# Copying the on-chip transposed projection weights out of PSUM in the prologue of a raw-semaphore macaron block (MoE FFN, SSM mixer, MoE FFN)

A Trainium2 kernel in raw Bass, reviewed for correctness before it was run.

## The reference

~~~python
import numpy as np
import jax
import jax.numpy as jnp
def _softmax(x, axis=-1):
    return jax.nn.softmax(x, axis=axis)
def _gelu(x):
    return jax.nn.gelu(x, approximate=True)
def _silu(x):
    return jax.nn.silu(x)
def _sigmoid(x):
    return jax.nn.sigmoid(x)
def _layernorm(x, axis=-1, eps=1e-05):
    m = jnp.mean(x, axis=axis, keepdims=True)
    v = jnp.var(x, axis=axis, keepdims=True)
    return (x - m) / jnp.sqrt(v + eps)
def _scatter_add(tgt, idx, src, axis=0):
    return tgt.at[idx].add(src)
def _segment_sum(src, seg, n):
    return jax.ops.segment_sum(src, seg, n)
kernel_name = 'mk_macaron_d1_jaxref_r8_79d78f'
def setup_inputs(seed: int=0):
    np.random.seed(seed)
    _w = jnp.asarray
    def _L0_attn_setup():
        import jax, jax.numpy as jnp
        import numpy as np
        LN_EPS = 1e-05
        def _linear(x, w, b):
            return x @ w.T + b
        def _layernorm(x, g, b):
            mu = jnp.mean(x, axis=-1, keepdims=True)
            var = jnp.var(x, axis=-1, keepdims=True)
            return (x - mu) * jax.lax.rsqrt(var + LN_EPS) * g + b
        def _depthwise_conv1d(x, w):
            xc = jnp.swapaxes(x, 1, 2)
            y = jax.lax.conv_general_dilated(xc, w, window_strides=(1,), padding=[(1, 1)], dimension_numbers=('NCH', 'OIH', 'NCH'), feature_group_count=w.shape[0])
            return jnp.swapaxes(y, 1, 2)
        def _ssm(x, A, B, C):
            bsz = x.shape[0]
            h0 = jnp.zeros((bsz, A.shape[0]), dtype=x.dtype)
            def step(h, xt):
                h = h @ A.T + xt @ B.T
                return (h, h @ C.T)
            _, ys = jax.lax.scan(step, h0, jnp.swapaxes(x, 0, 1))
            return jnp.swapaxes(ys, 0, 1)
        key = jax.random.key(seed)
        d_model, d_state, expand = (128, 64, 2)
        B, S = (4, 256)
        ks = jax.random.split(key, 16)
        sm = 1.0 / np.sqrt(d_model)
        inp = {'x': jax.random.normal(ks[0], (B, S, d_model), jnp.float32), 'w1_w': jax.random.normal(ks[1], (d_model, d_model), jnp.float32) * sm, 'w1_b': jnp.zeros((d_model,), jnp.float32), 'v1_w': jax.random.normal(ks[2], (d_model, d_model), jnp.float32) * sm, 'v1_b': jnp.zeros((d_model,), jnp.float32), 'w2_w': jax.random.normal(ks[3], (d_model, d_model), jnp.float32) * sm, 'w2_b': jnp.zeros((d_model,), jnp.float32), 'conv_w': jax.random.normal(ks[4], (d_model, 1, 3), jnp.float32) * (1.0 / np.sqrt(3.0)), 'A': jax.random.normal(ks[5], (d_state, d_state), jnp.float32) * 0.05, 'Bm': jax.random.normal(ks[6], (d_state, d_model), jnp.float32) * sm, 'Cm': jax.random.normal(ks[7], (d_model, d_state), jnp.float32) * (1.0 / np.sqrt(d_state)), 'ln1_g': jnp.ones((d_model,), jnp.float32), 'ln1_b': jnp.zeros((d_model,), jnp.float32), 'ln2_g': jnp.ones((d_model,), jnp.float32), 'ln2_b': jnp.zeros((d_model,), jnp.float32), 'ff1_w': jax.random.normal(ks[8], (expand * d_model, d_model), jnp.float32) * sm, 'ff1_b': jnp.zeros((expand * d_model,), jnp.float32), 'ff2_w': jax.random.normal(ks[9], (d_model, expand * d_model), jnp.float32) * (1.0 / np.sqrt(expand * d_model)), 'ff2_b': jnp.zeros((d_model,), jnp.float32)}
        return inp
    _L0_attn_in = _L0_attn_setup()
    def _L0_ffn_setup():
        import jax, jax.numpy as jnp
        import numpy as np
        B, S, DIM = (4, 256, 128)
        E, K, HID = (8, 2, 512)
        key = jax.random.key(seed)
        ks = jax.random.split(key, 8)
        init = lambda k, sh: jax.random.normal(k, sh, jnp.float32) * 0.02
        return {'x': jax.random.normal(ks[0], (B, S, DIM), jnp.float32), 'gate_w': init(ks[1], (DIM, E)), 'gate_b': jnp.zeros((E,), jnp.float32), 'w1': init(ks[2], (E, DIM, HID)), 'b1': jnp.zeros((E, HID), jnp.float32), 'w2': init(ks[3], (E, HID, DIM)), 'b2': jnp.zeros((E, DIM), jnp.float32), 'ws1': init(ks[4], (DIM, HID)), 'bs1': jnp.zeros((HID,), jnp.float32), 'ws2': init(ks[5], (HID, DIM)), 'bs2': jnp.zeros((DIM,), jnp.float32)}
    _L0_ffn_in = _L0_ffn_setup()
    _d = {'L0_attn_x': _L0_attn_in['x'], 'L0_attn_w1_w': _L0_attn_in['w1_w'], 'L0_attn_w1_b': _L0_attn_in['w1_b'], 'L0_attn_v1_w': _L0_attn_in['v1_w'], 'L0_attn_v1_b': _L0_attn_in['v1_b'], 'L0_attn_w2_w': _L0_attn_in['w2_w'], 'L0_attn_w2_b': _L0_attn_in['w2_b'], 'L0_attn_conv_w': _L0_attn_in['conv_w'], 'L0_attn_A': _L0_attn_in['A'], 'L0_attn_Bm': _L0_attn_in['Bm'], 'L0_attn_Cm': _L0_attn_in['Cm'], 'L0_attn_ln1_g': _L0_attn_in['ln1_g'], 'L0_attn_ln1_b': _L0_attn_in['ln1_b'], 'L0_attn_ln2_g': _L0_attn_in['ln2_g'], 'L0_attn_ln2_b': _L0_attn_in['ln2_b'], 'L0_attn_ff1_w': _L0_attn_in['ff1_w'], 'L0_attn_ff1_b': _L0_attn_in['ff1_b'], 'L0_attn_ff2_w': _L0_attn_in['ff2_w'], 'L0_attn_ff2_b': _L0_attn_in['ff2_b'], 'L0_ffn_gate_w': _L0_ffn_in['gate_w'], 'L0_ffn_gate_b': _L0_ffn_in['gate_b'], 'L0_ffn_w1': _L0_ffn_in['w1'], 'L0_ffn_b1': _L0_ffn_in['b1'], 'L0_ffn_w2': _L0_ffn_in['w2'], 'L0_ffn_b2': _L0_ffn_in['b2'], 'L0_ffn_ws1': _L0_ffn_in['ws1'], 'L0_ffn_bs1': _L0_ffn_in['bs1'], 'L0_ffn_ws2': _L0_ffn_in['ws2'], 'L0_ffn_bs2': _L0_ffn_in['bs2']}
    _x0 = _d['L0_attn_x']
    _d['L0_attn_x'] = jax.random.normal(jax.random.fold_in(jax.random.key(seed), 1), (8, 512, 128), dtype=_x0.dtype)
    del _x0
    return _d
def reference(L0_attn_x, L0_attn_w1_w, L0_attn_w1_b, L0_attn_v1_w, L0_attn_v1_b, L0_attn_w2_w, L0_attn_w2_b, L0_attn_conv_w, L0_attn_A, L0_attn_Bm, L0_attn_Cm, L0_attn_ln1_g, L0_attn_ln1_b, L0_attn_ln2_g, L0_attn_ln2_b, L0_attn_ff1_w, L0_attn_ff1_b, L0_attn_ff2_w, L0_attn_ff2_b, L0_ffn_gate_w, L0_ffn_gate_b, L0_ffn_w1, L0_ffn_b1, L0_ffn_w2, L0_ffn_b2, L0_ffn_ws1, L0_ffn_bs1, L0_ffn_ws2, L0_ffn_bs2):
    def _L0_attn_ref(x, w1_w, w1_b, v1_w, v1_b, w2_w, w2_b, conv_w, A, Bm, Cm, ln1_g, ln1_b, ln2_g, ln2_b, ff1_w, ff1_b, ff2_w, ff2_b):
        import jax, jax.numpy as jnp
        import numpy as np
        LN_EPS = 1e-05
        def _linear(x, w, b):
            return x @ w.T + b
        def _layernorm(x, g, b):
            mu = jnp.mean(x, axis=-1, keepdims=True)
            var = jnp.var(x, axis=-1, keepdims=True)
            return (x - mu) * jax.lax.rsqrt(var + LN_EPS) * g + b
        def _depthwise_conv1d(x, w):
            xc = jnp.swapaxes(x, 1, 2)
            y = jax.lax.conv_general_dilated(xc, w, window_strides=(1,), padding=[(1, 1)], dimension_numbers=('NCH', 'OIH', 'NCH'), feature_group_count=w.shape[0])
            return jnp.swapaxes(y, 1, 2)
        def _ssm(x, A, B, C):
            bsz = x.shape[0]
            h0 = jnp.zeros((bsz, A.shape[0]), dtype=x.dtype)
            def step(h, xt):
                h = h @ A.T + xt @ B.T
                return (h, h @ C.T)
            _, ys = jax.lax.scan(step, h0, jnp.swapaxes(x, 0, 1))
            return jnp.swapaxes(ys, 0, 1)
        residual = x
        h = _layernorm(x, ln1_g, ln1_b)
        x1 = _linear(h, w1_w, w1_b)
        xc = jax.nn.silu(_depthwise_conv1d(x1, conv_w))
        x_ssm = _ssm(xc, A, Bm, Cm)
        v = jax.nn.silu(_linear(h, v1_w, v1_b))
        h = _linear(x_ssm * v, w2_w, w2_b)
        x = h + residual
        residual = x
        h = _layernorm(x, ln2_g, ln2_b)
        h = _linear(jax.nn.gelu(_linear(h, ff1_w, ff1_b), approximate=False), ff2_w, ff2_b)
        return h + residual
    def _L0_ffn_ref(x, gate_w, gate_b, w1, b1, w2, b2, ws1, bs1, ws2, bs2):
        import jax, jax.numpy as jnp
        import numpy as np
        B, S, DIM = (4, 256, 128)
        E, K, HID = (8, 2, 512)
        orig_shape = x.shape
        xf = x.reshape(-1, DIM)
        logits = xf @ gate_w + gate_b
        top_w, top_i = jax.lax.top_k(logits, K)
        gw = jax.nn.softmax(top_w, axis=-1).astype(xf.dtype)
        combine = (gw[:, :, None] * jax.nn.one_hot(top_i, E, dtype=xf.dtype)).sum(axis=1)
        out = jnp.zeros_like(xf)
        for e in range(E):
            h = jax.nn.gelu(xf @ w1[e] + b1[e], approximate=False)
            out = out + combine[:, e:e + 1] * (h @ w2[e] + b2[e])
        shared = jax.nn.gelu(xf @ ws1 + bs1, approximate=False) @ ws2 + bs2
        return (out + shared).reshape(orig_shape)
    x = L0_attn_x
    x = x + 0.5 * _L0_ffn_ref(_layernorm(x, axis=-1), L0_ffn_gate_w, L0_ffn_gate_b, L0_ffn_w1, L0_ffn_b1, L0_ffn_w2, L0_ffn_b2, L0_ffn_ws1, L0_ffn_bs1, L0_ffn_ws2, L0_ffn_bs2)
    x = x + _L0_attn_ref(_layernorm(x, axis=-1), L0_attn_w1_w, L0_attn_w1_b, L0_attn_v1_w, L0_attn_v1_b, L0_attn_w2_w, L0_attn_w2_b, L0_attn_conv_w, L0_attn_A, L0_attn_Bm, L0_attn_Cm, L0_attn_ln1_g, L0_attn_ln1_b, L0_attn_ln2_g, L0_attn_ln2_b, L0_attn_ff1_w, L0_attn_ff1_b, L0_attn_ff2_w, L0_attn_ff2_b)
    x = x + 0.5 * _L0_ffn_ref(_layernorm(x, axis=-1), L0_ffn_gate_w, L0_ffn_gate_b, L0_ffn_w1, L0_ffn_b1, L0_ffn_w2, L0_ffn_b2, L0_ffn_ws1, L0_ffn_bs1, L0_ffn_ws2, L0_ffn_bs2)
    return x
_drawn_inputs = setup_inputs
def setup_inputs(seed=0):
    import zlib
    import numpy as np
    out = dict(_drawn_inputs(seed))
    spreads = {'L0_attn_w1_b': (0.0, 0.31),
     'L0_attn_v1_b': (0.0, 0.331),
     'L0_attn_w2_b': (0.0, 0.1),
     'L0_attn_ln1_g': (1.0, 0.2),
     'L0_attn_ln1_b': (0.0, 0.1),
     'L0_attn_ln2_g': (1.0, 0.2),
     'L0_attn_ln2_b': (0.0, 0.1),
     'L0_attn_ff1_b': (0.0, 0.1),
     'L0_attn_ff2_b': (0.0, 0.1),
     'L0_ffn_gate_b': (0.0, 0.1),
     'L0_ffn_b1': (0.0, 0.678),
     'L0_ffn_b2': (0.0, 0.1),
     'L0_ffn_bs1': (0.0, 0.501),
     'L0_ffn_bs2': (0.0, 0.1)}
    factors = {}
    for name, (base, spread) in spreads.items():
        noise = np.random.default_rng([zlib.crc32(name.encode()), seed]).standard_normal(out[name].shape)
        drawn = base * np.exp(spread * noise) if base else spread * noise
        out[name] = jnp.asarray(drawn.astype(out[name].dtype))
    for name, factor in factors.items():
        out[name] = (out[name] * factor).astype(out[name].dtype)
    return out
~~~

## The kernel before

This version read memory that it had not written, or went out of bounds:

~~~text
RuntimeError: Attempt to read data for psum tensor H1 (id: 2) accessed memory that's partially uninitialized
~~~

~~~python
from contextlib import ExitStack
import numpy as np
import concourse.bass as bass
from concourse import mybir
F32 = mybir.dt.float32
F32R = mybir.dt.float32r
ALU = mybir.AluOpType
ACT = mybir.ActivationFunctionType
AX = mybir.AxisListType
P = 128
TW = 512
SUB = TW // P
EPS = 1e-5
NEG = -3.0e38
CH = 16
def macaron_kernel(nc, x, w1_w, w1_b, v1_w, v1_b, w2_w, w2_b, conv_w, A, Bm, Cm, ln1_g, ln1_b, ln2_g, ln2_b,
                   ff1_w, ff1_b, ff2_w, ff2_b, gate_w, gate_b, ew1, eb1, ew2, eb2, sw1, sb1, sw2, sb2, out):
    NB, TS, D = x.shape
    E, _, HID = ew1.shape
    HC = HID // P
    NT = NB * TS // TW
    NS = NT * SUB
    NST = A.shape[0]
    HB = NT // 2
    assert D == P and TS == TW and NST * 2 == P and E * (NS // 2) == P
    x_view = x.rearrange("b (s p) d -> p (b s) d", p=P)
    out_view = out.rearrange("b (s p) d -> p (b s) d", p=P)
    cols, n_rows, row_loads = {}, 0, []
    for name, ap, n in (("b1", sb1.rearrange("(c p) -> c p", p=P), HC), ("eb1", eb1.rearrange("e (c p) -> (e c) p", p=P), E * HC),
                        ("b2", sb2, 1), ("eb2", eb2, E), ("w1_b", w1_b, 1),
                        ("v1_b", v1_b, 1), ("w2_b", w2_b, 1), ("ln1_g", ln1_g, 1), ("ln1_b", ln1_b, 1),
                        ("ln2_g", ln2_g, 1), ("ln2_b", ln2_b, 1), ("ff1_b", ff1_b.rearrange("(c p) -> c p", p=P), 2),
                        ("ff2_b", ff2_b, 1)):
        if len(ap.shape) == 1:
            ap = ap.rearrange("(a p) -> a p", a=1)
        cols[name] = n_rows
        row_loads.append((n_rows, n, ap))
        n_rows += n
    comb_dram = [nc.dram_tensor(f"comb{f}_dram", (NS, E, P), F32).ap() for f in range(2)]
    with ExitStack() as ctx:
        def sb(name, shape, dt=F32):
            return ctx.enter_context(nc.sbuf_tensor(name, shape, dt))
        def sem(name):
            return ctx.enter_context(nc.semaphore(name))
        x_tok = sb("x_tok", [P, NS, D])
        acc = sb("acc", [P, NT * TW])
        res_tok = acc[:, :].rearrange("p (s d) -> p s d", d=D)
        xhi = sb("xhi", [P, NT * TW], F32R)
        xlo = sb("xlo", [P, NT * TW], F32R)
        combB = sb("combB", [P, 2, NT * TW])
        hf = sb("hf", [P, 2, HC, TW])
        hhi = sb("hhi", [P, 2, HC, TW], F32R)
        hlo = sb("hlo", [P, 2, HC, TW], F32R)
        wraw = sb("wraw", [P, 2, 2, HC * P])
        whi = sb("whi", [P, 2, 2, HC * P], F32R)
        wlo = sb("wlo", [P, 2, 2, HC * P], F32R)
        nrm = sb("nrm", [P, 2, SUB, P])
        nrmT = nrm[:, :, :, :].rearrange("p v s d -> p v (s d)")
        tmp = sb("tmp", [P, 2, TW])
        xf, ob = tmp, tmp
        stats = sb("stats", [P, NS, 6])
        mean = sb("mean", [P, NS])
        lnt = sb("lnt", [P, 5, NS])
        ve = sb("ve", [P, NS])
        rstd = sb("rstd", [P, NS])
        neghalf = sb("neghalf", [P, NS])
        rank = sb("rank", [P, E])
        gb = sb("gb", [P, E])
        gw = sb("gw", [P, E])
        r_ = {k: sb(f"rt_{k}", [P, NS, E]) for k in ("lg", "a", "b", "sel1", "sel2", "comb")}
        r1 = {k: sb(f"r1_{k}", [P, NS]) for k in ("m1", "m2", "k1", "k2", "d", "ex", "s", "wa", "wb")}
        cT = sb("cT", [P, 2, P])
        ident = sb("ident", [P, P])
        rows = sb("rows", [P, P])
        colv = sb("colv", [P, n_rows])
        cw = sb("cw", [P, 3])
        x1p = sb("x1p", [P, 2, TW + 2])
        wT = sb("wT", [P, 9, P])
        pw = sb("pw", [P, 9, P])
        pwT = sb("pwT", [P, 9, P])
        H = [ctx.enter_context(nc.psum_tensor(f"H{c}", [P, TW], F32)) for c in range(HC)]
        Y = [ctx.enter_context(nc.psum_tensor(f"Y{c}", [P, TW], F32)) for c in range(2)]
        T = [ctx.enter_context(nc.psum_tensor(f"T{c}", [P, TW], F32)) for c in range(2)]
        def col(name, k=0):
            return colv[:, cols[name] + k:cols[name] + k + 1]
        s_x = sem("x_loaded")
        s_ld = sem("constants_loaded")
        s_zero = sem("constants_zeroed")
        s_abd = sem("A_blocks_loaded")
        s_id = sem("ident_ready")
        s_wT = sem("weights_transposed")
        s_wc = sem("weights_ready")
        s_pp = sem("power_squared")
        s_pw = sem("power_ready")
        s_out = sem("out_stored")
        s_own = sem("held")
        s_chain = sem("vector_chain")
        chain = [0]
        def link(ins):
            chain[0] += 1
            ins.then_inc(s_chain, 1)
            nc.vector.wait_ge(s_chain, chain[0])
        def need(eng, s, v):
            if not isinstance(v, int) or v > 0:
                eng.wait_ge(s, v)
        def hold(eng, s, v):
            if not isinstance(v, int) or v > 0:
                eng.wait_ge(s, v)
                eng.sem_inc(s_own, 1)
        def pairs(eng, body):
            body(0)
            with eng.Fori(1, NT // 2) as j:
                body(j)
        LN = [{n: sem(f"ln{k}_{n}") for n in ("stats", "aggr", "var", "rstd")} for k in range(5)]
        FN = ["nrm", "nrmT", "xf", "xhi", "xlo", "gates", "lg", "d", "ex", "comb", "combT", "cT", "cst", "wl0",
              "wl1", "cl0", "cl1", "hip", "w", "zero", "h", "gelu", "hhi", "split", "y", "yv", "acc", "ob", "obT", "xd"]
        FS = [{n: sem(f"ffn{f}_{n}") for n in FN} for f in range(2)]
        GN = ["res", "nrm", "nrmT", "hT", "p1", "pv", "x1e", "vs", "c1", "c2", "cv", "xc", "pu", "ue", "sp", "sd", "hs", "py",
              "gm", "pw", "oe", "oT", "rd"]
        G = {n: sem(f"attn_{n}") for n in GN}
        KN = ["nrm", "nrmT", "hT", "f1", "ge", "f2", "oe", "oT", "xr", "xd"]
        K = {n: sem(f"ff_{n}") for n in KN}
        def slot(t):
            return bass.ds(t * SUB, SUB)
        def tile(t):
            return bass.ds(t * TW, TW)
        def ln_stats(src, k):
            S = LN[k]
            with nc.vector.Fori(0, NT) as t:
                for s in range(SUB):
                    nc.vector.bn_stats(stats[:, t * SUB + s, :], src[:, t * SUB + s, :]).then_inc(S["stats"], 1)
            nc.vector.wait_ge(S["stats"], NS)
            TT, TS = nc.vector.tensor_tensor, nc.vector.tensor_scalar
            TT(lnt[:, 0], stats[:, :, 1], stats[:, :, 4], ALU.add).then_inc(S["aggr"], 1)
            TT(lnt[:, 1], stats[:, :, 1], stats[:, :, 4], ALU.subtract).then_inc(S["aggr"], 1)
            TT(lnt[:, 2], stats[:, :, 2], stats[:, :, 5], ALU.add).then_inc(S["aggr"], 1)
            nc.vector.wait_ge(S["aggr"], 2)
            TS(mean[:], lnt[:, 0], 0.5, None, ALU.mult).then_inc(S["aggr"], 1)
            TT(lnt[:, 3], lnt[:, 1], lnt[:, 1], ALU.mult).then_inc(S["aggr"], 1)
            nc.vector.wait_ge(S["aggr"], 3)
            TS(lnt[:, 4], lnt[:, 2], 1.0 / D, EPS, ALU.mult, ALU.add).then_inc(S["aggr"], 1)
            nc.vector.wait_ge(S["aggr"], 6)
            nc.vector.scalar_tensor_tensor(ve[:], lnt[:, 3], 0.25, lnt[:, 4], ALU.mult,
                                           ALU.add).then_inc(S["var"], 1)
        def ln_rstd(k):
            nc.gpsimd.wait_ge(LN[k]["var"], 1)
            nc.gpsimd.tensor_tensor(rstd[:], ve[:], neghalf[:], ALU.pow).then_inc(LN[k]["rstd"], 1)
        def normalise(dst, src, t, done):
            for s in range(SUB):
                i = t * SUB + s
                ins = nc.vector.tensor_scalar(dst[:, s, :], src[:, i, :], mean[:, bass.ds(i, 1)],
                                              rstd[:, bass.ds(i, 1)], ALU.subtract, ALU.mult)
            ins.then_inc(done, 1)
        def transpose_tile(bank, src, done):
            for s in range(SUB):
                ins = nc.tensor.transpose(bank[:, s * P:(s + 1) * P], src(s), ident[:])
            ins.then_inc(done, 1)
        NE = E + 1
        def ffn_sp(f):
            sp, S = nc.sync, FS[f]
            def load_w(n, par, a, b):
                need(sp, S["w"], n - 1)
                sp.dma_start(wraw[:, par, 0, :], a).then_inc(S[f"wl{par}"], 16)
                sp.dma_start(wraw[:, par, 1, :].rearrange("p (c d) -> p c d", d=D), b).then_inc(S[f"wl{par}"], 16)
            def load_comb(n, par):
                need(sp, S["yv"], (n - 1) * NT)
                src = comb_dram[f][:, bass.ds(n - 1, 1), :].rearrange("s e p -> e s p").to_broadcast([P, NS, P])
                sp.dma_start(combB[:, par, :].rearrange("q (s p) -> q s p", p=P), src).then_inc(S[f"cl{par}"], 16)
            def expert_w(n, par):
                load_w(n, par, ew1[bass.ds(n - 1, 1)].rearrange("a d h -> (a d) h"),
                       ew2[bass.ds(n - 1, 1)].rearrange("a (c p) d -> p (a c) d", p=P))
            if f:
                sp.wait_ge(FS[0]["w"], NE)
            load_w(0, 0, sw1, sw2.rearrange("(c p) d -> p c d", p=P))
            expert_w(1, 1)
            for h in range(2):
                sp.wait_ge(S["cT"], h + 1)
                sp.dma_start(comb_dram[f][h * (NS // 2):(h + 1) * (NS // 2)].rearrange("s e p -> (s e) p"),
                             cT[:, h, :]).then_inc(S["cst"], 16)
            sp.wait_ge(S["cst"], 32)
            if f:
                sp.wait_ge(K["xd"], NT)
            load_comb(1, 1)
            expert_w(2, 0)
            load_comb(2, 0)
            with sp.Fori(1, E // 2) as i:
                for u in (1, 0):
                    n = i * 2 + (2 - u)
                    expert_w(n, u)
                    load_comb(n, u)
        def ffn_pool(f):
            pool, S = nc.gpsimd, FS[f]
            if f:
                pool.wait_ge(K["xd"], NT)
            pool.memset(combB[:, 0, :], 1.0).then_inc(S["zero"], 1)
            pool.memset(acc[:], 0.0).then_inc(S["zero"], 1)
            ln_rstd(4 * f)
            def split_w(n, par, k):
                hold(pool, S[f"wl{par}"], 32 * (k + 1))
                hold(pool, S["y"], (n - 1) * NT)
                nc.gpsimd.tensor_copy(whi[:, par], wraw[:, par]).then_inc(S["hip"], 1)
                pool.wait_ge(S["hip"], n + 1)
                nc.gpsimd.tensor_tensor(wlo[:, par], wraw[:, par], whi[:, par].bitcast(F32),
                                        ALU.subtract).then_inc(S["w"], 1)
            split_w(0, 0, 0)
            def lo_pair(j):
                for v in range(2):
                    t = j * 2 + v
                    pool.wait_ge(S["xhi"], t + 1)
                    nc.gpsimd.tensor_tensor(xlo[:, tile(t)], xf[:, v], xhi[:, tile(t)].bitcast(F32),
                                            ALU.subtract).then_inc(S["xlo"], 1)
            pairs(pool, lo_pair)
            def add(n, j):
                for v in range(2):
                    t = j * 2 + v
                    g = n * NT + t
                    pool.wait_ge(S["yv"], g + 1)
                    if isinstance(n, int) and n == 0:
                        pool.wait_ge(S["zero"], 2)
                    else:
                        pool.wait_ge(S["acc"], g - NT + 1)
                    nc.gpsimd.tensor_tensor(acc[:, tile(t)], acc[:, tile(t)], tmp[:, v],
                                            ALU.add).then_inc(S["acc"], 1)
            def adds(n):
                with pool.Fori(0, NT // 2) as j:
                    add(n, j)
            split_w(1, 1, 0)
            adds(0)
            with pool.Fori(0, E // 2 - 1) as i:
                split_w(i * 2 + 2, 0, i + 1)
                adds(i * 2 + 1)
                split_w(i * 2 + 3, 1, i + 1)
                adds(i * 2 + 2)
            split_w(NE - 1, 0, E // 2)
            adds(NE - 2)
            adds(NE - 1)
        def experts(eng, expert):
            expert(0, 0)
            with eng.Fori(0, E // 2) as i:
                expert(i * 2 + 1, 1)
                expert(i * 2 + 2, 0)
        def ffn_act(f):
            act, S = nc.scalar, FS[f]
            def pair(j):
                for v in range(2):
                    t = j * 2 + v
                    act.wait_ge(S["nrmT"], t + 1)
                    need(act, S["gates"], t - 1)
                    need(act, S["xlo"], t - 1)
                    nc.scalar.activation(xf[:, v], T[v][:], ACT.Copy).then_inc(S["xf"], 1)
                    nc.scalar.activation(xhi[:, tile(t)], T[v][:], ACT.Copy).then_inc(S["xhi"], 1)
            pairs(act, pair)
            act.wait_ge(S["d"], 1)
            nc.scalar.activation(r1["ex"][:], r1["d"][:], ACT.Exp).then_inc(S["ex"], 1)
            for h in range(2):
                act.wait_ge(S["combT"], h + 1)
                nc.scalar.activation(cT[:, h], T[h][:, 0:P], ACT.Copy).then_inc(S["cT"], 1)
            def gelu(n, t, v):
                g = n * NT + t
                need(act, S["split"], g - 1)
                for c in range(HC):
                    hold(act, S["h"], g * HC + c + 1)
                    b = colv[:, bass.ds(n * HC + (cols["b1"] + c), 1)]
                    nc.scalar.activation(hf[:, v, c], H[c][:], ACT.Gelu, bias=b).then_inc(S["gelu"], 1)
            def expert(n, par):
                gelu(n, 0, 0)
                gelu(n, 1, 1)
                with act.Fori(1, NT // 2) as j:
                    for v in range(2):
                        gelu(n, j * 2 + v, v)
            experts(act, expert)
            def back(j):
                for v in range(2):
                    t = j * 2 + v
                    hold(act, S["acc"], (NE - 1) * NT + t + 1)
                    hold(act, S["obT"], t - 1)
                    nc.scalar.activation(nrmT[:, v], acc[:, tile(t)], ACT.Copy, scale=0.5).then_inc(S["ob"], 1)
            pairs(act, back)
        def ffn_dve(f):
            dve, S = nc.vector, FS[f]
            if f == 0:
                dve.wait_ge(s_x, 16 * NT)
            else:
                dve.wait_ge(K["xd"], NT)
            ln_stats(x_tok, 4 * f)
            dve.wait_ge(LN[4 * f]["rstd"], 1)
            def pair(j):
                for v in range(2):
                    need(dve, S["nrmT"], j * 2 + v - 1)
                    normalise(nrm[:, v], x_tok, j * 2 + v, S["nrm"])
            pairs(dve, pair)
            dve.wait_ge(S["gates"], NT)
            dve.wait_ge(s_ld, 16 * N_LD)
            ex3 = lambda a: a[:].unsqueeze(2).to_broadcast([P, NS, E])
            tok3 = lambda a: a[:].unsqueeze(1).to_broadcast([P, NS, E])
            lg, ta, tb, s1, s2, comb = (r_[k] for k in ("lg", "a", "b", "sel1", "sel2", "comb"))
            TT, TR, STT = nc.vector.tensor_tensor, nc.vector.tensor_reduce, nc.vector.scalar_tensor_tensor
            link(TT(lg[:], Y[0][:, 0:NS * E].rearrange("p (s e) -> p s e", e=E), tok3(gb), ALU.add))
            dve.sem_inc(S["lg"], 1)
            def pick(src, m, key, sel):
                link(TR(m[:], src[:], AX.X, ALU.max))
                link(TT(ta[:], src[:], ex3(m), ALU.is_equal))
                link(TT(tb[:], ta[:], tok3(rank), ALU.mult))
                link(TR(key[:], tb[:], AX.X, ALU.max))
                link(TT(sel[:], tok3(rank), ex3(key), ALU.is_equal))
            pick(lg, r1["m1"], r1["k1"], s1)
            link(nc.vector.tensor_scalar(ta[:], s1[:], -1.0, 1.0, ALU.mult, ALU.add))
            link(TT(tb[:], lg[:], ta[:], ALU.mult))
            link(STT(lg[:], s1[:], NEG, tb[:], ALU.mult, ALU.add))
            pick(lg, r1["m2"], r1["k2"], s2)
            TT(r1["d"][:], r1["m2"][:], r1["m1"][:], ALU.subtract).then_inc(S["d"], 1)
            dve.wait_ge(S["ex"], 1)
            link(nc.vector.tensor_scalar_add(r1["s"][:], r1["ex"][:], 1.0))
            link(nc.vector.reciprocal(r1["wa"][:], r1["s"][:]))
            link(TT(r1["wb"][:], r1["ex"][:], r1["wa"][:], ALU.mult))
            link(TT(ta[:], s1[:], ex3(r1["wa"]), ALU.mult))
            link(TT(tb[:], s2[:], ex3(r1["wb"]), ALU.mult))
            TT(comb[:], ta[:], tb[:], ALU.add).then_inc(S["comb"], 1)
            def split(n, t, v):
                g = n * NT + t
                need(dve, S["y"], g - 1)
                for q in range(2):
                    cs = slice(q * HC // 2, (q + 1) * HC // 2)
                    dve.wait_ge(S["gelu"], g * HC + (q + 1) * HC // 2)
                    nc.vector.tensor_copy(hhi[:, v, cs], hf[:, v, cs]).then_inc(S["hhi"], 1)
                for q in range(2):
                    cs = slice(q * HC // 2, (q + 1) * HC // 2)
                    dve.wait_ge(S["hhi"], g * 2 + q + 1)
                    ins = TT(hlo[:, v, cs], hf[:, v, cs], hhi[:, v, cs].bitcast(F32), ALU.subtract)
                ins.then_inc(S["split"], 1)
            def weigh(n, t, v, par):
                g = n * NT + t
                dve.wait_ge(S["y"], g + 1)
                need(dve, S["acc"], g - 1)
                b = colv[:, bass.ds(n + cols["b2"], 1)]
                STT(tmp[:, v], Y[v][:], b, combB[:, par, tile(t)], ALU.add, ALU.mult).then_inc(S["yv"], 1)
            def expert(n, par):
                split(n, 0, 0)
                if not (isinstance(n, int) and n == 0):
                    weigh(n - 1, NT - 1, 1, 1 - par)
                if isinstance(n, int):
                    dve.wait_ge(S["zero"], 2)
                elif par:
                    dve.wait_ge(S["cl1"], (n + 1) * 8)
                else:
                    dve.wait_ge(S["cl0"], n * 8)
                split(n, 1, 1)
                weigh(n, 0, 0, par)
                with dve.Fori(1, NT // 2) as j:
                    split(n, j * 2, 0)
                    weigh(n, j * 2 - 1, 1, par)
                    split(n, j * 2 + 1, 1)
                    weigh(n, j * 2, 0, par)
            experts(dve, expert)
            weigh(NE - 1, NT - 1, 1, 0)
            def back(j):
                for v in range(2):
                    t = j * 2 + v
                    dve.wait_ge(S["obT"], t + 1)
                    xs = x_tok[:, slot(t), :]
                    TT(xs, xs, T[v][:].rearrange("p (s d) -> p s d", d=D), ALU.add).then_inc(S["xd"], 1)
            pairs(dve, back)
        def ffn_pe(f):
            pe, S = nc.tensor, FS[f]
            def pair(j):
                for v in range(2):
                    t = j * 2 + v
                    pe.wait_ge(S["nrm"], t + 1)
                    need(pe, S["xhi"], t - 1)
                    transpose_tile(T[v], lambda s: nrm[:, v, s, :], S["nrmT"])
                for v in range(2):
                    t = j * 2 + v
                    pe.wait_ge(S["xf"], t + 1)
                    for s in range(SUB):
                        ins = nc.tensor.matmul(Y[0][:, bass.ds((t * SUB + s) * E, E)], xf[:, v, s * P:(s + 1) * P],
                                               gw[:], start=True, stop=True)
                    ins.then_inc(S["gates"], 1)
            pairs(pe, pair)
            pe.wait_ge(S["xhi"], NT)
            def up(n, t, par):
                g = n * NT + t
                if isinstance(n, int):
                    pe.wait_ge(S["xlo"], t + 1)
                for c in range(HC):
                    need(pe, S["gelu"], (g - 1) * HC + c + 1)
                    ws = slice(c * P, (c + 1) * P)
                    nc.tensor.matmul(H[c][:], whi[:, par, 0, ws], xhi[:, tile(t)], start=True, stop=False)
                    nc.tensor.matmul(H[c][:], whi[:, par, 0, ws], xlo[:, tile(t)], start=False, stop=False)
                    nc.tensor.matmul(H[c][:], wlo[:, par, 0, ws], xhi[:, tile(t)], start=False,
                                     stop=True).then_inc(S["h"], 1)
            def down(n, t, v, par):
                g = n * NT + t
                pe.wait_ge(S["split"], g + 1)
                need(pe, S["yv"], g - 1)
                for c in range(HC):
                    ws = slice(c * P, (c + 1) * P)
                    nc.tensor.matmul(Y[v][:], whi[:, par, 1, ws], hhi[:, v, c], start=c == 0, stop=False)
                    nc.tensor.matmul(Y[v][:], whi[:, par, 1, ws], hlo[:, v, c], start=False, stop=False)
                    ins = nc.tensor.matmul(Y[v][:], wlo[:, par, 1, ws], hhi[:, v, c], start=False, stop=c == HC - 1)
                ins.then_inc(S["y"], 1)
            def expert(n, par):
                pe.wait_ge(S["w"], n + 1)
                up(n, 0, par)
                if not (isinstance(n, int) and n == 0):
                    down(n - 1, NT - 1, 1, 1 - par)
                else:
                    pe.wait_ge(S["lg"], 1)
                    pe.wait_ge(S["comb"], 1)
                    for h in range(2):
                        cs = r_["comb"][:, h * (NS // 2):(h + 1) * (NS // 2), :].rearrange("p s e -> p (s e)")
                        nc.tensor.transpose(T[h][:, 0:P], cs, ident[:]).then_inc(S["combT"], 1)
                up(n, 1, par)
                down(n, 0, 0, par)
                with pe.Fori(1, NT // 2) as j:
                    up(n, j * 2, par)
                    down(n, j * 2 - 1, 1, par)
                    up(n, j * 2 + 1, par)
                    down(n, j * 2, 0, par)
            experts(pe, expert)
            down(NE - 1, NT - 1, 1, 0)
            pe.wait_ge(S["cT"], 2)
            def back(j):
                for v in range(2):
                    t = j * 2 + v
                    pe.wait_ge(S["ob"], t + 1)
                    need(pe, S["xd"], t - 1)
                    transpose_tile(T[v], lambda s: nrm[:, v, s, :], S["obT"])
            pairs(pe, back)
        v_all = combB[:, 0, :]
        V = combB[:, 1, 0:HB * TW].rearrange("p (b t) -> p b t", t=TW)
        hT, cvb, xcb = hf[:, :, 0], hf[:, :, 1], hf[:, :, 2]
        hst = hf[:, 0, 3]
        BANKS = H
        def at(j, h):
            return j + HB * h
        def sweeps():
            L = CH.bit_length() - 1
            out_ = []
            for l in range(L):
                s = 1 << l
                out_.append((l, s - 1, 2 * s - 1, 2 * s, TW // (2 * s)))
            k = 1
            while k < TW // CH:
                out_.append((L + k.bit_length() - 1, CH - 1, CH - 1 + CH * k, CH, TW // CH - k))
                k *= 2
            for l in reversed(range(L)):
                s = 1 << l
                out_.append((l, 2 * s - 1, 3 * s - 1, 2 * s, TW // (2 * s) - 1))
            return out_
        def pieces(cnt):
            nb = max(1, min(HB, TW // cnt))
            return [(b, min(nb, HB - b)) for b in range(0, HB, nb)]
        def strided(b, nb, first, stride, cnt):
            return V[:, b:b + nb, first:first + stride * (cnt - 1) + 1:stride]
        def attn_dve():
            dve = nc.vector
            TT, STT = nc.vector.tensor_tensor, nc.vector.scalar_tensor_tensor
            dve.wait_ge(FS[0]["xd"], NT)
            ln_stats(x_tok, 1)
            dve.wait_ge(LN[1]["rstd"], 1)
            with dve.Fori(0, NT) as t:
                normalise(res_tok[:, slot(t), :], x_tok, t, G["res"])
            dve.wait_ge(G["res"], NT)
            ln_stats(res_tok, 2)
            dve.wait_ge(LN[2]["rstd"], 1)
            dve.wait_ge(s_ld, 16 * N_LD)
            def mix(j):
                for h in range(2):
                    need(dve, G["nrmT"], j * 2 + h - 1)
                    normalise(nrm[:, h], res_tok, at(j, h), G["nrm"])
                for h in range(2):
                    k = j * 2 + h
                    dve.wait_ge(G["x1e"], k + 1)
                    need(dve, G["xc"], k - 1)
                    nc.vector.tensor_scalar(cvb[:, h], x1p[:, h, 0:TW], cw[:, 0:1], None, ALU.mult).then_inc(G["c1"], 1)
                for i in (1, 2):
                    for h in range(2):
                        k = j * 2 + h
                        dve.wait_ge(G["c1" if i == 1 else "c2"], k + 1)
                        STT(cvb[:, h], x1p[:, h, i:i + TW], cw[:, i:i + 1], cvb[:, h], ALU.mult,
                            ALU.add).then_inc(G["c2" if i == 1 else "cv"], 1)
                for h in range(2):
                    dve.wait_ge(G["pu"], j * 2 + h + 1)
                    hs = slice(h * NST, (h + 1) * NST)
                    nc.vector.tensor_copy(combB[hs, 1, bass.ds(j * TW, TW)], Y[h][hs, :]).then_inc(G["ue"], 1)
            pairs(dve, mix)
            done = 0
            dve.wait_ge(G["ue"], NT)
            for n, (_, _, dst, st, cnt) in enumerate(sweeps()):
                for b, nb in pieces(cnt):
                    dve.wait_ge(G["sp"], done + 1)
                    v = strided(b, nb, dst, st, cnt)
                    TT(v, v, BANKS[done % 4][:, 0:nb * cnt].rearrange("p (b c) -> p b c", c=cnt),
                       ALU.add).then_inc(G["sd"], 1)
                    done += 1
            def gate(j):
                for h in range(2):
                    k = j * 2 + h
                    dve.wait_ge(G["py"], k + 1)
                    need(dve, G["pw"], k - 1)
                    TT(cvb[:, h], H[h][:], combB[:, 0, tile(at(j, h))], ALU.mult).then_inc(G["gm"], 1)
                for h in range(2):
                    dve.wait_ge(G["oT"], j * 2 + h + 1)
                    xs = res_tok[:, slot(at(j, h)), :]
                    TT(xs, xs, T[h][:].rearrange("p (s d) -> p s d", d=D), ALU.add).then_inc(G["rd"], 1)
            pairs(dve, gate)
            dve.wait_ge(G["rd"], NT)
            ln_stats(res_tok, 3)
            dve.wait_ge(LN[3]["rstd"], 1)
            def feed(j):
                for v in range(2):
                    need(dve, K["nrmT"], j * 2 + v - 1)
                    normalise(nrm[:, v], res_tok, j * 2 + v, K["nrm"])
                for v in range(2):
                    xs = x_tok[:, slot(j * 2 + v), :]
                    TT(xs, xs, res_tok[:, slot(j * 2 + v), :], ALU.add).then_inc(K["xr"], 1)
                for v in range(2):
                    t = j * 2 + v
                    dve.wait_ge(K["oT"], t + 1)
                    dve.wait_ge(K["xr"], t + 1)
                    xs = x_tok[:, slot(t), :]
                    TT(xs, xs, T[v][:].rearrange("p (s d) -> p s d", d=D), ALU.add).then_inc(K["xd"], 1)
            pairs(dve, feed)
        def attn_pool():
            for k in (1, 2, 3):
                ln_rstd(k)
        def attn_act():
            act = nc.scalar
            def mix(j):
                for h in range(2):
                    k = j * 2 + h
                    act.wait_ge(G["nrmT"], k + 1)
                    need(act, G["pv"], k - 1)
                    nc.scalar.activation(hT[:, h], T[h][:], ACT.Identity, scale=col("ln1_g"),
                                         bias=col("ln1_b")).then_inc(G["hT"], 1)
                for h in range(2):
                    k = j * 2 + h
                    act.wait_ge(G["p1"], k + 1)
                    need(act, G["cv"], k - 1)
                    nc.scalar.activation(x1p[:, h, 1:TW + 1], H[2 * h][:], ACT.Identity,
                                         bias=col("w1_b")).then_inc(G["x1e"], 1)
                    hold(act, G["pv"], k + 1)
                    nc.scalar.activation(combB[:, 0, tile(at(j, h))], H[2 * h + 1][:], ACT.Silu,
                                         bias=col("v1_b")).then_inc(G["vs"], 1)
                for h in range(2):
                    k = j * 2 + h
                    act.wait_ge(G["cv"], k + 1)
                    need(act, G["pu"], k - 1)
                    nc.scalar.activation(xcb[:, h], cvb[:, h], ACT.Silu).then_inc(G["xc"], 1)
            pairs(act, mix)
            act.wait_ge(G["sd"], N_SW)
            def gate(j):
                hold(act, G["py"], j * 2)
                nc.scalar.activation(hst, combB[:, 1, bass.ds(j * TW, TW)], ACT.Copy).then_inc(G["hs"], 1)
                for h in range(2):
                    k = j * 2 + h
                    act.wait_ge(G["pw"], k + 1)
                    need(act, G["oT"], k - 1)
                    nc.scalar.activation(ob[:, h], H[2 + h][:], ACT.Identity, bias=col("w2_b")).then_inc(G["oe"], 1)
            pairs(act, gate)
            def feed(j):
                for v in range(2):
                    t = j * 2 + v
                    act.wait_ge(K["nrmT"], t + 1)
                    need(act, K["f1"], (t - 1) * 2)
                    nc.scalar.activation(hT[:, v], T[v][:], ACT.Identity, scale=col("ln2_g"),
                                         bias=col("ln2_b")).then_inc(K["hT"], 1)
                for v in range(2):
                    t = j * 2 + v
                    need(act, K["f2"], t - 1)
                    for c in range(2):
                        act.wait_ge(K["f1"], t * 2 + c + 1)
                        nc.scalar.activation(hf[:, v, 1 + c], H[2 * v + c][:], ACT.Gelu,
                                             bias=col("ff1_b", c)).then_inc(K["ge"], 1)
                for v in range(2):
                    t = j * 2 + v
                    act.wait_ge(K["f2"], t + 1)
                    need(act, K["oT"], t - 1)
                    nc.scalar.activation(ob[:, v], Y[v][:], ACT.Identity, bias=col("ff2_b")).then_inc(K["oe"], 1)
            pairs(act, feed)
        def attn_pe():
            pe = nc.tensor
            MM = nc.tensor.matmul
            def mix(j):
                for h in range(2):
                    k = j * 2 + h
                    pe.wait_ge(G["nrm"], k + 1)
                    need(pe, G["hT"], k - 1)
                    transpose_tile(T[h], lambda s: nrm[:, h, s, :], G["nrmT"])
                for h in range(2):
                    k = j * 2 + h
                    pe.wait_ge(G["hT"], k + 1)
                    need(pe, G["x1e"], k - 1)
                    MM(H[2 * h][:], wT[:, W1], hT[:, h], start=True, stop=True).then_inc(G["p1"], 1)
                    need(pe, G["vs"], k - 1)
                    MM(H[2 * h + 1][:], wT[:, V1], hT[:, h], start=True, stop=True).then_inc(G["pv"], 1)
                for h in range(2):
                    k = j * 2 + h
                    pe.wait_ge(G["xc"], k + 1)
                    need(pe, G["ue"], k - 1)
                    MM(Y[h][h * NST:(h + 1) * NST, :], wT[:, BM, 0:NST], xcb[:, h], start=True,
                       stop=True).then_inc(G["pu"], 1)
            pairs(pe, mix)
            pe.wait_ge(G["vs"], NT)
            done = 0
            pe.wait_ge(G["ue"], NT)
            for n, (l, src, _, st, cnt) in enumerate(sweeps()):
                if done:
                    pe.wait_ge(G["sd"], done)
                for b, nb in pieces(cnt):
                    MM(BANKS[done % 4][:, 0:nb * cnt].rearrange("p (b c) -> p b c", c=cnt), pwT[:, l],
                       strided(b, nb, src, st, cnt), start=True, stop=True).then_inc(G["sp"], 1)
                    done += 1
            pe.wait_ge(G["sd"], done)
            def gate(j):
                pe.wait_ge(G["hs"], j + 1)
                for h in range(2):
                    k = j * 2 + h
                    need(pe, G["gm"], k - 1)
                    hs = slice(h * NST, (h + 1) * NST)
                    MM(H[h][:], wT[hs, CM, :], hst[hs, :], start=True, stop=True).then_inc(G["py"], 1)
                for h in range(2):
                    k = j * 2 + h
                    pe.wait_ge(G["gm"], k + 1)
                    need(pe, G["oe"], k - 1)
                    MM(H[2 + h][:], wT[:, W2], cvb[:, h], start=True, stop=True).then_inc(G["pw"], 1)
                for h in range(2):
                    k = j * 2 + h
                    pe.wait_ge(G["oe"], k + 1)
                    need(pe, G["rd"], k - 1)
                    transpose_tile(T[h], lambda s: ob[:, h, s * P:(s + 1) * P], G["oT"])
            pairs(pe, gate)
            pe.wait_ge(G["rd"], NT)
            def feed(j):
                for v in range(2):
                    t = j * 2 + v
                    pe.wait_ge(K["nrm"], t + 1)
                    need(pe, K["xd"], t - 1)
                    transpose_tile(T[v], lambda s: nrm[:, v, s, :], K["nrmT"])
                for v in range(2):
                    t = j * 2 + v
                    pe.wait_ge(K["hT"], t + 1)
                    need(pe, K["ge"], (t - 1) * 2)
                    for c in range(2):
                        MM(H[2 * v + c][:], wT[:, F1 + c], hT[:, v], start=True, stop=True).then_inc(K["f1"], 1)
                for v in range(2):
                    t = j * 2 + v
                    need(pe, K["oe"], t - 1)
                    for c in range(2):
                        pe.wait_ge(K["ge"], t * 2 + c + 1)
                        ins = MM(Y[v][:], wT[:, F2 + c], hf[:, v, 1 + c], start=c == 0, stop=c == 1)
                    ins.then_inc(K["f2"], 1)
                for v in range(2):
                    t = j * 2 + v
                    pe.wait_ge(K["oe"], t + 1)
                    transpose_tile(T[v], lambda s: ob[:, v, s * P:(s + 1) * P], K["oT"])
            pairs(pe, feed)
        N_SW = sum(len(pieces(cnt)) for _, _, _, _, cnt in sweeps())
        stage = hf[:, 0].rearrange("p c t -> p (c t)").rearrange("p (b d) -> p b d", d=P)
        W1, V1, W2, F1, F2, BM, CM = 0, 1, 2, 3, 5, 7, 8
        loads = [(stage[:, W1], w1_w), (stage[:, V1], v1_w), (stage[:, W2], w2_w),
                 (stage[:, F1:F1 + 2], ff1_w.rearrange("(c p) d -> p c d", p=P)),
                 (stage[:, F2:F2 + 2], ff2_w.rearrange("p (c d) -> p c d", d=P)),
                 (stage[0:NST, BM], Bm), (stage[:, CM, 0:NST], Cm), (stage[:, CM, NST:P], Cm),
                 (cw[:], conv_w.rearrange("d a k -> d (a k)")), (gw[:], gate_w),
                 (gb[:], gate_b.rearrange("(a e) -> a e", a=1).to_broadcast([P, E]))]
        loads += [(rows[r:r + n, :], ap) for r, n, ap in row_loads]
        N_LD = len(loads)
        SQ = 9
        block = ctx.enter_context(nc.Block())
        @block.sync
        def _(sp):
            for t in range(NT):
                sp.dma_start(x_tok[:, t * SUB:(t + 1) * SUB, :], x_view[:, t * SUB:(t + 1) * SUB, :]).then_inc(s_x, 16)
            for dst, src in loads:
                sp.dma_start(dst, src).then_inc(s_ld, 16)
            sp.wait_ge(s_zero, 1)
            for h in range(2):
                sp.dma_start(pw[h * NST:(h + 1) * NST, 0, h * NST:(h + 1) * NST], A).then_inc(s_abd, 16)
            ffn_sp(0)
            ffn_sp(1)
            with sp.Fori(0, NT) as t:
                sp.wait_ge(FS[1]["xd"], t + 1)
                sp.dma_start(out_view[:, slot(t), :], x_tok[:, slot(t), :]).then_inc(s_out, 16)
            sp.wait_ge(s_out, 16 * NT)
        @block.gpsimd
        def _(pool):
            pool.memset(pw[:, 0, :], 0.0).then_inc(s_zero, 1)
            pool.memset(ident[:], 0.0).then_inc(s_zero, 1)
            pool.memset(x1p[:], 0.0).then_inc(s_zero, 1)
            pool.memset(neghalf[:], -0.5).then_inc(s_zero, 1)
            for e in range(E):
                pool.memset(rank[:, e:e + 1], float(E - e)).then_inc(s_zero, 1)
            pool.wait_ge(s_zero, 4 + E)
            nc.gpsimd.affine_select(out=ident[:], in_=ident[:], compare_op=ALU.not_equal, fill=1.0, base=0,
                                    pattern=[[-1, P]], channel_multiplier=1).then_inc(s_id, 1)
            ffn_pool(0)
            attn_pool()
            ffn_pool(1)
        @block.scalar
        def _(act):
            for b in range(2):
                act.wait_ge(s_wT, b + 1)
                nc.scalar.activation(wT[:, 4 * b:4 * b + 4].rearrange("p b d -> p (b d)"), H[b][:],
                                     ACT.Copy).then_inc(s_wc, 1)
            act.wait_ge(s_wT, 3)
            nc.scalar.activation(wT[:, CM], H[2][:, 0:P], ACT.Copy).then_inc(s_wc, 1)
            nc.scalar.activation(colv[:], H[2][:, P:P + n_rows], ACT.Copy).then_inc(s_wc, 1)
            nc.scalar.activation(pwT[:, 0], H[2][:, 2 * P:3 * P], ACT.Copy).then_inc(s_wc, 1)
            for l in range(1, SQ):
                act.wait_ge(s_pp, l)
                nc.scalar.activation(pw[:, l], H[3][:, 0:P], ACT.Copy).then_inc(s_pw, 1)
                nc.scalar.activation(pwT[:, l], H[3][:, P:2 * P], ACT.Copy).then_inc(s_pw, 1)
            ffn_act(0)
            attn_act()
            ffn_act(1)
        @block.vector
        def _(dve):
            ffn_dve(0)
            attn_dve()
            ffn_dve(1)
        @block.tensor
        def _(pe):
            pe.wait_ge(s_id, 1)
            pe.wait_ge(s_ld, 16 * N_LD)
            pe.wait_ge(s_abd, 32)
            TR = nc.tensor.transpose
            for b in range(7):
                ins = TR(H[b // 4][:, b % 4 * P:b % 4 * P + P], stage[:, b], ident[:])
                if b == 3:
                    ins.then_inc(s_wT, 1)
            TR(H[1][:, 3 * P:3 * P + NST], stage[0:NST, BM], ident[0:NST, 0:NST]).then_inc(s_wT, 1)
            TR(H[2][:, 0:P], stage[:, CM], ident[:])
            TR(H[2][:, P:P + n_rows], rows[0:n_rows, :], ident[0:n_rows, 0:n_rows])
            TR(H[2][:, 2 * P:3 * P], pw[:, 0], ident[:]).then_inc(s_wT, 1)
            pe.wait_ge(s_wc, 5)
            for l in range(1, SQ):
                if l > 1:
                    pe.wait_ge(s_pw, 2 * (l - 1))
                nc.tensor.matmul(H[3][:, 0:P], pwT[:, l - 1], pw[:, l - 1], start=True, stop=True)
                nc.tensor.matmul(H[3][:, P:2 * P], pw[:, l - 1], pwT[:, l - 1], start=True,
                                 stop=True).then_inc(s_pp, 1)
            pe.wait_ge(s_pw, 2 * (SQ - 1))
            ffn_pe(0)
            attn_pe()
            ffn_pe(1)
_INS = ['L0_attn_x', 'L0_attn_w1_w', 'L0_attn_w1_b', 'L0_attn_v1_w', 'L0_attn_v1_b', 'L0_attn_w2_w', 'L0_attn_w2_b',
        'L0_attn_conv_w', 'L0_attn_A', 'L0_attn_Bm', 'L0_attn_Cm', 'L0_attn_ln1_g', 'L0_attn_ln1_b', 'L0_attn_ln2_g',
        'L0_attn_ln2_b', 'L0_attn_ff1_w', 'L0_attn_ff1_b', 'L0_attn_ff2_w', 'L0_attn_ff2_b', 'L0_ffn_gate_w',
        'L0_ffn_gate_b', 'L0_ffn_w1', 'L0_ffn_b1', 'L0_ffn_w2', 'L0_ffn_b2', 'L0_ffn_ws1', 'L0_ffn_bs1', 'L0_ffn_ws2',
        'L0_ffn_bs2']
_OUTS = [((8, 512, 128), 'float32')]
def kernel(**inputs):
    import numpy as _np
    import concourse.bacc as _bacc
    from concourse import mybir as _mybir
    from concourse.bass_utils import run_bass_kernel_spmd as _run
    nc = _bacc.Bacc("TRN2", target_bir_lowering=False, num_devices=1)
    arrays, args = {}, []
    for name in _INS:
        a = _np.ascontiguousarray(inputs[name])
        arrays[f"in_{name}_dram"] = a
        args.append(nc.dram_tensor(f"in_{name}_dram", a.shape, _mybir.dt.from_np(a.dtype), kind="ExternalInput").ap())
    for i, (shape, dtype) in enumerate(_OUTS):
        dt = _mybir.dt.from_np(_np.dtype(dtype))
        args.append(nc.dram_tensor(f"out_{i}_dram", shape, dt, kind="ExternalOutput").ap())
    macaron_kernel(nc, *args)
    r = _run(nc, [arrays], core_ids=[0])
    got = tuple(r.results[0][f"out_{i}_dram"] for i in range(len(_OUTS)))
    return got[0]
~~~

## The change

The prologue transposes eight weight blocks on the tensor engine into two PSUM banks, and the scalar engine copies each bank into `wT`. The last block, `Bm`, has only `NST` = 64 rows, so its transpose fills only half of its 128 columns. The copy now takes exactly the columns that were written: 512 from the first bank and 448 from the second. The rest of the kernel is unchanged.

~~~diff
--- before.py
+++ after.py
@@ -700,9 +700,10 @@
         @block.scalar
         def _(act):
             for b in range(2):
                 act.wait_ge(s_wT, b + 1)
-                nc.scalar.activation(wT[:, 4 * b:4 * b + 4].rearrange("p b d -> p (b d)"), H[b][:],
+                n = (4 if b == 0 else 3) * P + (0 if b == 0 else NST)
+                nc.scalar.activation(wT[:, 4 * b:4 * b + 4].rearrange("p b d -> p (b d)")[:, 0:n], H[b][:, 0:n],
                                      ACT.Copy).then_inc(s_wc, 1)
             act.wait_ge(s_wT, 3)
             nc.scalar.activation(wT[:, CM], H[2][:, 0:P], ACT.Copy).then_inc(s_wc, 1)
             nc.scalar.activation(colv[:], H[2][:, P:P + n_rows], ACT.Copy).then_inc(s_wc, 1)
~~~

## The check

The check is the build for the chip, then a run in the instruction-level simulator with its race detector on. The run must end, and the outputs must be finite and agree with the reference within bounds. The ways it can end:

A. it passes
B. a data race: two accesses to the same memory (SBUF, PSUM or DRAM) that nothing orders, a PSUM bank conflict among them
C. a semaphore race: a wait that different increments can meet, or an increment or clear that is not ordered with a wait and can change what the wait sees
D. deadlock or hang: instructions wait on each other for ever, whether the build finds the cycle, the simulator stops, or the run times out
E. NaN or inf turns up in an output or on the way
F. wrong values: finite, but they differ from the reference by more than the check allows
G. a read of memory that was never written or still holds another tile's data, or an access out of bounds
H. the build refuses the kernel: no space, an operand or instruction that the hardware rules do not allow, or a check of the builder such as low-precision accumulation
I. the chip stops the program with an error

## The review, before the run

**The changed lines.** For `b == 0`, n = 512, and `H[0]` receives four full transposes. For `b == 1`, n = 3·128 + 64 = 448. `H[1]` receives blocks 4 to 6 in columns 0–383 and `Bm` in 384–447. Source and destination shapes agree. The unwritten `wT[:, BM, 64:128]` is never read, because the only use is `wT[:, BM, 0:NST]`. The reported fault is closed.

**Rest of the prologue.**
- `H[2]`: columns 0–127, 128–182 (`n_rows` = 55) and 256–383 are written, and exactly those are read.
- `s_wc` reaches 5 and `s_pw` reaches 16, as waited.
- `pw[:, 0]` is zeroed before the A blocks land (`s_zero`, `s_abd`).
- `stage` lives in `hf`. Its reads finish before `s_wT` = 3, which precedes any gelu write.

**Counts.**
- `wl0` serves experts 0, 2, 4, 6, 8, so 32·5 is right. `cl1` waits (n+1)·8 = 16, 32 and so on, and `cl0` waits n·8.
- `h`, `gelu`, `split`, `y`, `yv` and `acc` follow g = n·8 + t. The PE order (up g+1, then down g) and the DVE order (split g+1, then weigh g) do not block each other.
- Each awaited semaphore has one ordered incrementer, or waits for all its DMAs. `s_own` has two incrementing engines but no waiter.

**Scan.** There are 15 pieces over nine levels, and `pw` indices run 0–8. The strided slices end at 511 or below. PE waits for `sd` between levels, so in-place updates see complete sources.

**Attention and feed-forward.** `T`, `H`, `Y`, `hT`, `cvb`, `xcb`, `ob`, `x1p` and `nrm` are each guarded by the consumer's count from two tiles earlier. `acc` as `res_tok` is ordered through `xd`, and `combB` reuse through `K["xd"]`. `Y[0]` is protected by `lg` before the first down projection.

**Numerics.** Variance from even/odd `bn_stats` is right. Gate logits use full fp32, and the FFN uses a three-term hi/lo product. A near-tie in the second router is a small risk.

**Least trusted place: `xf, ob = tmp, tmp`.** In the gating phase Pool reads `xf[:, v]` in `lo_pair`, and later DVE writes the same bytes in `weigh` through `STT(tmp[:, v], ...)`. The orderings are:
- Scalar engine: `need(act, S["xlo"], t - 1)`. The last tile, t = 7, asks only for `xlo` ≥ 6.
- PE: `pe.wait_ge(S["xlo"], t + 1)`. Before `down(0, 0)` it has run `up(0, 0)` and `up(0, 1)`, so it knows only `xlo` ≥ 2. Through the scalar engine it knows 6.
- DVE: `weigh(0, 0, 0)` waits for `y` ≥ 1. Its `need(dve, S["acc"], g - 1)` is -1 and is skipped. `gates` ≥ 8 covers PE's reads of `xf`, not Pool's.

Pool's reads for t = 6 (`xf[:, 0]`, `xlo` = 7) and t = 7 (`xf[:, 1]`, `xlo` = 8) are therefore ordered before neither `weigh(0, 0, 0)` nor `weigh(0, 1, 1)`. For the latter, `acc` ≥ 0 is empty and PE has reached only `xlo` ≥ 3 directly. The first wait to close the gap is `acc` ≥ 1 at g = 2. Pool's other later signal, `w` = 2, is not consumed by PE until expert 1.

In time, Pool finishes long before, since routing and the first expert tile lie between, so the values would be right. A detector that follows semaphore thresholds sees a write after an unordered read. One that credits the semaphore's current value would not. A DVE or PE wait on `xlo` ≥ NT before the first `weigh` would close it. The second FFN has the same gap.

A: 0.38
B: 0.46
C: 0.03
D: 0.03
E: 0.01
F: 0.04
G: 0.03
H: 0.01
I: 0.01

Forecast: B

## The result

The version failed with a data race.

~~~text
RaceCondition: Single-core race (core 0)
WRITE(tmp) without proper synchronization with prior op READ(tmp) which is Pool instruction #30, but this WRITE is only synchronized with Pool instructions through #29.
Prior Instruction I-266 :  PL TensorTensor out=[dt.float32r@xlo_set:R[Pool_tmp_273][[4096, 128], [1, 512]]] in=[dt.float32@tmp_set:[[1024, 128], [1, 512]], dt.float32@xhi_set:R[Pool_tmp_271][[4096, 128], [1, 512]]] op=AluOpType.subtract  update:S[ffn0_xlo]++1
Current Instruction I-2259 : DVE TensorScalarPtr wait:S[ffn0_y]>=1 out=[dt.float32@tmp_set:[[1024, 128], [1, 512]]] in=[dt.float32@Y0_set:[[512, 128], [1, 512]], dt.float32@colv_set+36:[[55, 128], [1, 1]], dt.float32@combB_set:[[8192, 128], [1, 512]]] op0=AluOpType.add reverse0=False op1=AluOpType.mult reverse1=False apply_transpose=False is_tensor_scalar_addr=False is_scalar_tensor_tensor=True is_tensor_tensor_scan=False negate_second_output=False  update:S[ffn0_yv]++1
~~~

## The repair

A later version passed the same check. Against the failing version:

~~~diff
--- before.py
+++ after.py
@@ -340,6 +340,7 @@
                     weigh(n - 1, NT - 1, 1, 1 - par)
                 if isinstance(n, int):
                     dve.wait_ge(S["zero"], 2)
+                    dve.wait_ge(S["xlo"], NT)
                 elif par:
                     dve.wait_ge(S["cl1"], (n + 1) * 8)
                 else:
~~~

## Why

**The two accesses.** The line `xf, ob = tmp, tmp` gives one buffer two jobs. In the gating phase the scalar engine writes a raw tile to `xf[:, v]`, PE reads it for the gate logits, and Pool reads it in `lo_pair` to form `xlo`. In the expert phase DVE overwrites the same bytes in `weigh`: `STT(tmp[:, v], Y[v][:], b, combB[:, par, tile(t)], ALU.add, ALU.mult)`.

The writer named by the tool is `weigh(0, 0, 0)`:
- It waits for `S[ffn0_y]>=1`.
- It writes `tmp_set` with no offset, which is `tmp[:, 0]`.
- Its bias is `colv_set+36`. The `b1` rows number 4 and the `eb1` rows 32, so `b2` starts at column 36 and n is 0.

The reader is Pool's subtract that increments `ffn0_xlo`. It also reads `tmp_set` with no offset, so v is 0. Its other addresses are held in registers, so it belongs to the loop over j = 1 to 3, where v = 0 means t = 2, 4 or 6.

**What DVE knows at that write.**
- `dve.wait_ge(S["y"], g + 1)` asks for `y` ≥ 1, which PE raises after `down(0, 0)`.
- Before that, PE ran `up(0, 0)` and `up(0, 1)`, whose `pe.wait_ge(S["xlo"], t + 1)` reach only 2.
- PE also waited for `xhi` ≥ 8. The scalar engine issues that last copy after `need(act, S["xlo"], t - 1)` with t = 7, which is `xlo` ≥ 6.
- `need(dve, S["acc"], g - 1)` has the value -1, so no wait is emitted.
- `dve.wait_ge(S["gates"], NT)` covers PE's reads of `xf`, but not Pool's last two.

The strongest fact is therefore `xlo` ≥ 6, which orders the reads of t = 0 to 5. The read of t = 6 from `xf[:, 0]` is the first left open. This fits the tool's wording, in which the write is synchronised with Pool through #29 and the read is #30. The trip comes from the addresses and thresholds, not from counting up to 30.

By the same arithmetic, the read of t = 7 from `xf[:, 1]` is not ordered before `weigh(0, 1, 1)`, whose `acc` threshold is 0. The checker stopped before reaching that pair.

**The change itself.** Narrowing the `wT` copy to 512 and 448 columns has nothing to do with the race. It removed the uninitialised read of `H1`, which had ended the earlier run in the prologue. The `tmp` lines are identical in both versions, so the race was already in the code and was exposed once the run got further.

**The repair.** The one added line is `dve.wait_ge(S["xlo"], NT)`. It sits in the `isinstance(n, int)` branch of `expert`, which runs only for `expert(0, 0)`, ahead of `weigh(n, 0, 0, par)`. `xlo` is incremented once per tile by the subtract itself, so 8 means all eight reads of `xf` are done. DVE runs in order, so every later `weigh` is covered as well, including the one on `tmp[:, 1]`. `ffn_dve` is called for both FFNs with their own semaphores, so the second is covered too.

This cures the fault, because the wait is on the completion of the very instructions that read. It cannot close a cycle: the `xlo` subtracts wait on `xhi` and do not depend on any `weigh` of the same FFN. The later version passed the check.

**What is not settled.** No run shows whether any value was ever wrong, or whether the second FFN would have been flagged without the repair.

## On a chip

The missing order is real on a chip as well: the Trainium skill's architecture overview says the engines run independently and that unsynchronised concurrent access to the same memory is a real hazard. If Pool's subtract for tile 6 were late enough, `xlo` would be formed from the weighted expert output instead of the activations, and that tile's FFN result would be wrong. By the code, the DVE routing chain and the first expert tile stand between the two accesses, so Pool would probably finish first; this was not run on a chip.

## The review in hindsight

The review was right, and it named the buffer, both instructions and the missing wait. The deciding step was to turn each wait into a number at one point. The scalar engine's "last tile, t = 7, asks only for `xlo` ≥ 6", PE's direct waits give 2, and `need(dve, S["acc"], g - 1)` "is -1 and is skipped". That leaves the tile 6 read in `xf[:, 0]` open against `weigh(0, 0, 0)`, which is the pair the tool printed.

It also separated `gates`, which covers PE's reads, from `xlo`, which covers Pool's. Without that distinction the `gates` ≥ 8 wait looks sufficient.

The fix it proposed, a DVE or PE wait on `xlo` ≥ NT before the first `weigh`, is what the repair does on DVE. Its one hesitation was whether the detector would credit a semaphore's current value. The message, "only synchronized with Pool instructions through #29", fits a detector that goes by the waited thresholds. There is no real flaw in the reasoning.

## What to carry to other kernels

When one buffer serves two phases under two names, list every reader of the first phase and find, for each one, the wait that covers its last trip before the second phase's first write. A reuse guard two tiles deep leaves the last two tiles uncovered when its loop ends, so unless another wait orders them, the next phase needs a wait for the full count. A guard such as `need` that drops non-positive thresholds gives no protection on its first trips. An error that stops a run early can hide a race further on, so a fix in the prologue does not vouch for the rest.
